# A change to a kernel

A Trainium2 kernel in raw Bass. Each change is traced through the code before it is run; then its result is given, and at the end why.

## The inputs

From the reference program:

~~~python
kernel_name = 'mk_flamingo_gated_d1_seqx_r4_6e7309'
~~~

The reference program's inputs, by name, type and shape:

~~~text
x: float32 [4, 512, 512]
ctx_2048: float32 [4, 512, 512]
mask_BxSx4224_bf0: bool [4, 512, 1056]
g_xattn: float32 [1]
g_ffn: float32 [1]
L0_xattn_wq: float32 [512, 512]
L0_xattn_wk: float32 [512, 512]
L0_xattn_wv: float32 [512, 512]
L0_xattn_wo: float32 [512, 512]
L0_ffn_up_weight: float32 [2048, 512]
L0_ffn_down_weight: float32 [512, 2048]
L0_ffn_up_scale: float32 [2048]
L0_ffn_down_scale: float32 [512]
L0_ffn_output_scale: float32 [1]
~~~

## The kernel

This version passes the check below. Parts that the changes do not touch are left out, as marked.

~~~python
from contextlib import ExitStack
import concourse.bass as bass
from concourse import mybir
F32 = mybir.dt.float32
F32R = mybir.dt.float32r
ALU = mybir.AluOpType
ACT = mybir.ActivationFunctionType
AX = mybir.AxisListType
P = 128
HI, LO = 0, 1
PASSES = ((HI, HI), (HI, LO), (LO, HI))
def gated_block(nc, x, x_turned, ctx_kv, ctx_turned, g_xattn, g_ffn, wk, wq, wv, wo, ffn_w, up_scale, down_scale,
                output_scale, out):
    BATCH, ROWS, DIM = x.shape
    HC = ffn_w.shape[0]
    HG = HC // 2
    RT = ROWS // P
    DC = DIM // P
    KEYS = ctx_kv.shape[1] + ROWS
    KC = KEYS // P
    EPS = 1e-5
# ... lines 22 to 28 stand in the diff
    PROJS_ALL = PROJS_FIRST + PROJS_BATCH * (BATCH - 1) + 2 * 4
    SPLIT = {W_K: 0, W_Q: DC, W_V: 2 * DC, W_O: 3 * DC}
    def turn0(b):
        return RT + TURNS_BATCH * b
    def proj0(b):
        return PROJS_FIRST + PROJS_BATCH * b
    row_tiles = "(r p) d -> p r d"
    x_v = x.rearrange("b (r p) d -> b p r d", p=P)
    ctx_v = ctx_kv.rearrange("b (r p) d -> b p r d", p=P)
    x_turned_v = x_turned.rearrange("b (c p) k -> b p c k", p=P)
    ctx_turned_v = ctx_turned.rearrange("b (c p) k -> b p c k", p=P)
    out_v = out.rearrange("b (r p) d -> p (b r) d", p=P)
    with ExitStack() as stack:
# ... lines 42 to 45 left out
        def sem(name):
            return stack.enter_context(nc.semaphore(name))
        A11, A12, A21, A22, S1, S2, S3, S4 = range(8)
# ... lines 49 to 51 left out
        def at(name, kb, shape, dt=F32):
            return nc.alloc_sbuf_tensor_at(name, shape, dt, offset=base + kb * KB)
        rows = at("rows", 0, [P, BATCH * RT, DIM])
        weights = at("weights", 32, [P, 4, 2, DC, DIM], F32R)
        four_x = at("four_x", 96, [P, 4, 2, DC, ROWS], F32R)
# ... lines 57 to 59 left out
        probsT = at("probsT", 160, [P, 2, KC, ROWS], F32R)
        probs = at("probs", 192, [P, RT, KEYS])
        first_normed = at("first_normed", 200, [P, RT, DIM])
        raw_ctx = at("raw_ctx", 208, [P, RT, DIM])
        normed = at("normed", 208, [P, RT, DIM])
        turned_x = at("turned_x", 208, [P, DC, ROWS])
        raw_w = at("raw_w", 216, [P, 1024])
        raw_late = at("raw_late", 204, [P, 1024])
        all_facts = at("all_facts", 216, [P, 2, ROWS])
        raw_q = at("raw_q", 120, [P, DC, ROWS])
        raw_new = at("raw_new", 152, [P, DC, ROWS])
        raw_t = at("raw_t", 176, [P, KC, ROWS])
        s3_op = at("s3_op", 216, [P, 2, 2, 2 * P], F32R)
        HALF = (slice(0, 2 * P), slice(2 * P, 4 * P))
        TOP, BOTTOM = slice(0, 2), slice(2, 4)
# ... lines 75 to 78 left out
        def q_left(i, s):
            if i == S3:
                return s3_op[:, s]
            buf, chunks, cols = {A11: (qT, TOP, 0), A12: (qT, BOTTOM, 0), A22: (qT, BOTTOM, 1), S1: (qT, TOP, 1),
                                 S2: (new_side, TOP, 0), S4: (new_side, TOP, 1)}[i]
            return buf[:, s, chunks, HALF[cols]]
        def t_place(i):
            k = (T1, T2, T3, T4).index(i)
            return slice(2 * k, 2 * k + 2)
        def key_right(i, s):
            if i in (B11, B21):
                return ctx_side[:, s, TOP if i == B11 else BOTTOM, :]
            if i == B22:
                return new_side[:, s, BOTTOM, :]
            return probsT[:, s, t_place(i), :]
        HR = 4
        hid_split = at("hid_split", 32, [P, HR, 2, ROWS], F32R)
        down_signs = at("down_signs", 48, [P, HC, DIM], F32R)
        ops_a = at("ops_a", 80, [P, 4, 2, 2, ROWS], F32R)
        ops_b = at("ops_b", 160, [P, 3, 2, 2, ROWS], F32R)
        hid1_slots = at("hid1", 112, [P, HC, ROWS])
        up_ops = at("up_ops", 144, [P, 2, 8, 2 * P], F32R)
        sums = at("sums", 184, [P, 3, ROWS])
        p1_copy, p17, p16 = (sums[:, i, :] for i in range(3))
        hid0 = at("hid0", 192, [P, HR, ROWS])
# ... lines 104 to 113 stand in the diff
            return hid1_slots[:, (q + HG) % HC, :]
        def right(i):
            return ops_a[:, i] if i < 4 else ops_b[:, i - 4]
        out_gain = sb("out_gain", [P, DIM])
        ident = sb("ident", [P, P])
        hid_gain = sb("hid_gain", [P, HC])
        stats = sb("stats", [P, RT, 6])
        mean_var = sb("mean_var", [P, RT, 2])
        var_eps = sb("var_eps", [P, RT])
        minus_half = sb("minus_half", [P, RT])
        eps = sb("eps", [P, RT])
        mean_rstd = sb("mean_rstd", [P, 2, RT])
        rstd = mean_rstd[:, 1, :]
        block_rows = nc.dram_tensor("block_rows", (BATCH, DIM, ROWS), F32).ap()
        block_rows_v = block_rows.rearrange("b (c p) k -> b p c k", p=P)
        squares_v = block_rows.rearrange("b (j a) (r i n) -> b i a r j n", a=SQ, i=P // SQ, n=SQ)
        rows_away = nc.dram_tensor("rows_away", (P, 2 * RT, DIM), F32).ap()
        row_facts = nc.dram_tensor("row_facts", (BATCH - 1, 2, RT, P), F32).ap()
# ... lines 132 to 142 left out
        ones = at("ones", 176, [P, 2 * P], mybir.dt.bfloat16)
# ... lines 144 to 156 left out
        small_in, ctx_in, out_stored = map(sem, ("small_in", "ctx_in", "out_stored"))
        x0_in = [sem(f"x0_in{i}") for i in range(RT)]
        x_in = {b: sem(f"x_in{b}") for b in range(1, BATCH)}
        wk_in = [sem(f"wk_in{i}") for i in range(DC)]
        w_in = {w: sem(f"w_in{w}") for w in (W_Q, W_V, W_O)}
        signs_in, late_in = sem("signs_in"), sem("late_in")
        means_out, facts_stored, facts_in, turned_x_in = map(sem, (
            "means_out", "facts_stored", "facts_in", "turned_x_in"))
        centred, turned_normed, next_hi, next_lo = map(sem, ("centred", "turned_normed", "next_hi", "next_lo"))
        ident_zero, ident_ready, half_ready = map(sem, ("ident_zero", "ident_ready", "half_ready"))
        tanh_done, gain_done = sem("tanh_done"), sem("gain_done")
        w_hi = sem("w_hi")
        w_ready = {w: sem(f"w_ready{w}") for w in (W_K, W_Q, W_V, W_O)}
        first_rstd = sem("first_rstd")
        turned, turn_hi, turn_lo = map(sem, ("turned", "turn_hi", "turn_lo"))
        proj_done, proj_hi, proj_lo, raw_kq = map(sem, ("proj_done", "proj_hi", "proj_lo", "raw_kq"))
        t_sums, t_hi, t_ready, s_sums, s_hi, s_ready = map(sem, (
            "t_sums", "t_hi", "t_ready", "s_sums", "s_hi", "s_ready"))
        scored, score_p1, score_c11, score_sums, max_done, exp_done = map(sem, (
            "scored", "score_p1", "score_c11", "score_sums", "max_done", "exp_done"))
        ctx_hi, ctx_ready = sem("ctx_hi"), sem("ctx_ready")
        stats_done, meanvar_done, eps_done, rstd_done, normed_done = map(sem, (
            "stats_done", "meanvar_done", "eps_done", "rstd_done", "normed_done"))
        inv_done, rowgain_done = sem("inv_done"), sem("rowgain_done")
        wo_done, attended = sem("wo_done"), sem("attended")
        signs_ready, left_ready = sem("signs_ready"), sem("left_ready")
        rows_spilled, rows_back = sem("rows_spilled"), sem("rows_back")
# ... lines 184 to 189 stand in the diff
        x_sums, x_hi, x_ready = map(sem, ("x_sums", "x_hi", "x_ready"))
        up_done, p1_out, up_sums, relu_done = map(sem, ("up_done", "p1_out", "up_sums", "relu_done"))
        hid_hi, hid_ready = sem("hid_hi"), sem("hid_ready")
        down_done, acc_out, acc_scaled, out_ready = map(sem, ("down_done", "acc_out", "acc_scaled", "out_ready"))
        odd_scaled, pool_scaled, pool_out_ready = map(sem, ("odd_scaled", "pool_scaled", "pool_out_ready"))
        last_scaled = sem("last_scaled")
        ones_ready = sem("ones_ready")
        LAST = RT * (BATCH - 1)
        LAST_DOWNS = [(q, r) for r in (0, 1) for q in (HC - 4, HC - 3, HC - 2)] + [(HC - 1, 0), (HC - 1, 1)] + [
            (q, r) for r in (2, 3) for q in (HC - 4, HC - 3, HC - 2, HC - 1)]
        PAIR_END = [(HC - 2, 0), (HC - 2, 1), (HC - 1, 0), (HC - 1, 1), (HC - 2, 2), (HC - 1, 2), (HC - 2, 3), (HC - 1, 3)]
        def accumulated(c, r):
            if c % 2:
# ... lines 203 to 210 left out
            return q // 2 + HG * (q % 2)
        def last_down(r):
            return RT * (HC * BATCH - 4) + LAST_DOWNS.index((HC - 1, r)) + 1
        AT_P1, AT_P7, AT_P6, AT_P2, AT_P5, AT_P4, AT_P3 = range(7)
        AT_P17, AT_P16, AT_C22, AT_C21, AT_C12 = range(5)
        X_ORDER = (B11, B21, B22, T1, T3, T2, T4)
        SIGNS = [("down", 0), ("down", 4), ("down", 1), ("down", 5), ("up", 0), ("up", 1)]
        LATE_DOWN = (2, 6, 3, 7)
        for i, block_index in enumerate(LATE_DOWN):
            SIGNS += [("down", block_index), ("up", i + 2)]
        SIGNS += [("up", g) for g in range(2 + len(LATE_DOWN), 2 * HG)]
        OWN_PLACE = [SIGNS.index(("down", i)) for i in LATE_DOWN[1:]]
# ... lines 223 to 228 stand in the diff
            return 4 * pair + SUM_ORDER[pair].index(i) + 1
        def right_raw(pair, i):
            b_half = raw_x[pair]
            b11, b21, b12, b22 = b_half[:, 0, 0:2, :], b_half[:, 0, 2:4, :], b_half[:, 1, 0:2, :], b_half[:, 1, 2:4, :]
            if pair == 0:
                return {B11: b11, B21: b21, B22: b22, T1: b11, T3: b12, T2: b22, T4: b21}[i]
            return {B11: b11, B21: b21, B22: b22, T1: b12, T3: normed[:, 0:2, :], T2: normed[:, 2:4, :], T4: b21}[i]
        def product_done(g, k):
            return 7 * g + k + 1
        def sum_done(g, k):
            return 5 * g + k + 1
        def x_at(pair, i):
            return 7 * pair + X_ORDER.index(i) + 1
        LAST_POOL, LAST_DVE = 0, (1, 2, 3)
        SCORE_ORDER = (A11, S3, A12, S2, S1, A22, S4)
# ... lines 244 to 250 stand in the diff
            return len(order) * b + order.index(i) + 1
        def product_scored(b, i, t):
            return 14 * b + 2 * SCORE_ORDER.index(i) + t + 1
        def score_sum(b, k, t):
            return 10 * b + 2 * k + t + 1
        def kq_out(b, e):
            return 2 * DC * b + e + 1
        def values_out(b, i):
            return 2 * DC * b + i + 1
        def tile_done(b, t):
            return RT * b + TILE_ORDER.index(t) + 1
        def turned_split(b):
# ... lines 263 to 267 left out
        def _(sp):
            def load_signs(n):
                kind, i = SIGNS[n]
                block = ffn_w[i if kind == "down" else HG + i % HG]
                if n in OWN_PLACE:
                    k = OWN_PLACE.index(n)
                    if k == 0:
                        sp.wait_ge(x_ready, 7)
                    else:
                        sp.wait_ge(signs_ready, OWN_PLACE[k - 1] + 1)
                    sp.dma_start(raw_late[:, :], block).then_inc(late_in, 16)
                else:
                    k = MAIN_PLACE.index(n)
                    if k >= 1:
                        sp.wait_ge(signs_ready, MAIN_PLACE[k - 1] + 1)
                    sp.dma_start(raw_w[:, :], block).then_inc(signs_in, 16)
# ... lines 284 to 293 left out
            sp.dma_start(raw_of[W_V], wv.rearrange(row_tiles, p=P)).then_inc(w_in[W_V], 16)
            for i, g in enumerate((g_xattn, g_ffn, output_scale)):
                sp.dma_start(gates_raw[:, i:i + 1], g.rearrange("(a n) -> a n", a=1).broadcast_to([P, 1])
                             ).then_inc(small_in, 16)
            sp.dma_start(out_gain[:, :], down_scale.rearrange("(a n) -> a n", a=1).broadcast_to([P, DIM])
                         ).then_inc(small_in, 16)
            sp.dma_start(hid_gain[:, :], up_scale).then_inc(small_in, 16)
            sp.wait_ge(w_ready[W_K], DC)
            sp.dma_start(rows[:, RT:2 * RT, :], x_v[1]).then_inc(x_in[1], 16)
            sp.wait_ge(w_ready[W_Q], DC)
            sp.dma_start(raw_of[W_O], wo.rearrange(row_tiles, p=P)).then_inc(w_in[W_O], 16)
            def store_squares(b, squares):
                sp.wait_ge(block_turned, RT * (b + 1))
# ... lines 307 to 312 stand in the diff
            def context_rows(b):
                sp.wait_ge(ctx_ready, turned_split(b) + 1)
                sp.wait_ge(t_sums, nth(T_SUMS, b, T4))
                sp.dma_start(raw_ctx[:, :, :], ctx_v[b]).then_inc(ctx_in, 16)
            def next_rows(b):
                sp.wait_ge(ctx_ready, values_split(b - 1) + 1)
                sp.dma_start(turned_x[:, :, :], x_turned_v[b]).then_inc(turned_x_in, 16)
            def next_facts(b):
                sp.wait_ge(rstd_done, b)
                sp.wait_ge(means_out, b)
                sp.dma_start(row_facts[b - 1].rearrange("s r p -> p s r"), mean_rstd[:, :, :],
                             allow_slow_non_contiguous=True).then_inc(facts_stored, 16)
                sp.wait_ge(facts_stored, 16 * b)
                sp.wait_ge(scored, product_scored(b - 1, S3, 1))
                sp.dma_start(all_facts[:, :, :], row_facts[b - 1:b].rearrange("a s r p -> a s (r p)").broadcast_to(
                    [P, 2, ROWS])).then_inc(facts_in, 16)
            for b in range(BATCH):
                context_rows(b)
                if b + 2 == BATCH:
                    sp.wait_ge(attended, 2 * RT)
                    sp.dma_start(rows_away, rows[:, 0:2 * RT, :]).then_inc(rows_spilled, 16)
                if b == 0:
# ... lines 335 to 354 stand in the diff
            for n in range(4, signs_at("down", 2)):
                load_signs(n)
            for g in (2, 3, 4):
                load_signs(signs_at("up", g) - 1)
                load_signs(signs_at("down", LATE_DOWN[g - 1]) - 1)
            store_squares(2, late_squares)
            load_signs(signs_at("up", 5) - 1)
            load_signs(signs_at("up", 6) - 1)
            sp.wait_ge(rows_spilled, 16)
            block_rows_back(2)
            load_signs(signs_at("up", 7) - 1)
            store_squares(3, late_squares)
            block_rows_back(3)
            for n in range(signs_at("up", 8) - 1, HG + 11):
                load_signs(n)
# ... lines 370 to 372 left out
            for n in range(HG + 11, HG + 13):
                load_signs(n)
            store(0)
            store(1)
            load_signs(HG + 13)
            store(2)
            store(3)
            load_signs(HG + 14)
            store(RT)
            store(RT + 1)
            load_signs(HG + 15)
# ... lines 384 to 393 left out
        def _(pool):
# ... lines 395 to 419 left out
            def weight_low(w, i):
                pool.wait_ge(w_hi, SPLIT[w] + i + 1)
                pool.tensor_tensor(weights[:, w, LO, i, :], raw_of[w][:, i, :], weights[:, w, HI, i, :].bitcast(F32),
                                   ALU.subtract).then_inc(w_ready[w], 1)
            def context_low(n):
                pool.wait_ge(ctx_hi, n + 1)
                pool.tensor_tensor(ctx_side[:, LO], raw_ctx[:, :, :], ctx_side[:, HI].bitcast(F32),
                                   ALU.subtract).then_inc(ctx_ready, 1)
# ... lines 428 to 454 left out
            def left_sums(g):
                a = up_ops[:, g % 2]
                pool.wait_ge(signs_ready, signs_at("up", g))
                pool.tensor_tensor(a[:, S3], a[:, A11].bitcast(F32), a[:, A21].bitcast(F32), ALU.subtract
                                   ).then_inc(left_ready, 1)
                pool.tensor_tensor(a[:, S1], a[:, A21].bitcast(F32), a[:, A22].bitcast(F32), ALU.add
                                   ).then_inc(left_ready, 1)
                pool.wait_ge(left_ready, 4 * g + 2)
                pool.tensor_tensor(a[:, S2], a[:, S1].bitcast(F32), a[:, A11].bitcast(F32), ALU.subtract
                                   ).then_inc(left_ready, 1)
                pool.wait_ge(left_ready, 4 * g + 3)
                pool.tensor_tensor(a[:, S4], a[:, A12].bitcast(F32), a[:, S2].bitcast(F32), ALU.subtract
# ... lines 467 to 479 left out
        def _(pe):
            def turn_job(n, tiles):
                if n >= RT:
                    pe.wait_ge(turn_lo, n - 3)
                bank = turn_bank(n)
                for k, tile in enumerate(tiles):
                    last = pe.transpose(bank[:, k * P:(k + 1) * P], tile, ident[:, :])
                last.then_inc(turned, 1)
            def cols(src):
                return [src[:, k * P:(k + 1) * P] for k in range(4)]
            def product(bank, lhs, rhs, start, stop):
                for i, (l, r) in enumerate(PASSES):
                    last = pe.matmul(bank, lhs(l), rhs(r), start=start and i == 0, stop=stop and i == 2)
                return last
            def proj_job(n, terms):
                for i, (lhs, rhs) in enumerate(terms):
# ... lines 496 to 499 left out
            def feature_major(w, e):
                return [(out_of(weights[:, w], e, c * P, (c + 1) * P), out_of(xT, c, 0, ROWS)) for c in range(DC)]
            def v_terms(r):
                return [(out_of(xT, c, r * P, (r + 1) * P), out_of(weights[:, W_V], c, 0, DIM)) for c in range(DC)]
            def attn_terms(e):
                new = [(out_of(new_side, r, e * P, (e + 1) * P), out_of(probsT, DC + r, 0, ROWS)) for r in range(RT)]
                old = [(out_of(ctx_side, r, e * P, (e + 1) * P), out_of(probsT, r, 0, ROWS)) for r in range(RT)]
                return new, old
            def score_bank(i, t):
                if i in (A11, A12):
                    return proj[:, t, :]
                return score[0 if i in (S3, A22) else 1][:, t, :]
            def score_product(b, i, t):
                for c in range(2):
                    for k, (l, r) in enumerate(PASSES):
                        last = pe.matmul(score_bank(i, t), q_left(i, l)[:, c, t * P:(t + 1) * P],
                                         key_right(SCORE_RIGHT[i], r)[:, c, :],
                                         start=i in (A11, S3, S2) and c == 0 and k == 0, stop=c == 1 and k == 2,
                                         skip_group_check=True)
                last.then_inc(scored, 1)
            def scores(b):
# ... lines 521 to 535 left out
                pe.wait_ge(s_ready, nth(S_LO, b, S2))
                for t in range(2):
                    score_product(b, S2, t)
# ... lines 539 to 543 left out
                pe.wait_ge(s_ready, nth(S_LO, b, A22))
                for t in range(2):
                    pe.wait_ge(score_sums, score_sum(b, AT_P17, t))
                    score_product(b, A22, t)
# ... lines 548 to 552 left out
            def turn_probs(b, i):
                t, side = TURN_ORDER[i]
                pe.wait_ge(exp_done, tile_done(b, t))
                turn_job(turn0(b) + i, cols(probs[:, t, side * 512:(side + 1) * 512]))
            def v_jobs(b):
                if b == 0:
                    pe.wait_ge(w_ready[W_V], DC)
                for r in range(RT):
                    if r < 2:
                        pe.wait_ge(score_c11, 2 * b + r + 1)
                    else:
                        pe.wait_ge(proj_lo, values_out(b, r - 2))
                    for i, (lhs, rhs) in enumerate(v_terms(r)):
                        last = product(proj_bank(proj0(b) + r), lhs, rhs, i == 0, i == DC - 1)
                    last.then_inc(proj_done, 1)
                    if r == 1:
                        pe.wait_ge(score_sums, 10 * (b + 1))
# ... lines 570 to 576 stand in the diff
                    for s in (HI, LO):
                        last = pe.matmul(bank, up_ops[:, g % 2, left, c * P:(c + 1) * P], right(i)[:, s, c, :],
                                         start=start and c == 0 and s == HI, stop=stop and c == 1 and s == LO,
                                         skip_group_check=True)
                last.then_inc(up_done, 1)
            def down(c, q, r):
                n = HC * c + q
                if r == 0:
                    pe.wait_ge(hid_ready, n + 1)
                if q == 0 and c == 0:
                    pe.wait_ge(attended, RT * (BATCH - 1) + r + 1)
                elif q == 0:
                    pe.wait_ge(acc_out if r % 2 else acc_scaled, 2 * (c - 1) + r // 2 + 1)
                for s in (HI, LO):
                    last = pe.matmul(wide(r), hid_split[:, n % HR, s, r * P:(r + 1) * P], down_signs[:, chunk_of(q), :],
                                     start=(q == 0 and s == HI), stop=(q == HC - 1 and s == LO))
# ... lines 593 to 595 left out
            def up_group(pair, j, piece):
# ... lines 597 to 619 left out
                up_product(g, AT_P6, c, S2, T2, True, True)
# ... lines 621 to 630 left out
                up_product(g, AT_P4, b, A22, T4, False, True)
# ... lines 632 to 637 left out
            def batch(b):
                last_batch = b + 1 == BATCH
                scores(b)
                v_jobs(b)
                n = proj0(b)
                pe.wait_ge(turn_lo, turn0(b) + RT)
                for e in range(DC):
                    new, old = attn_terms(e)
                    if e >= 1:
                        pe.wait_ge(proj_lo, values_out(b, DC + e - 2))
                    for i, (lhs, rhs) in enumerate(new):
                        if e == 0:
                            pe.wait_ge(proj_lo, values_out(b, max(i, 2)))
                        last = product(proj[:, e % 2, :], lhs, rhs, i == 0, False)
# ... lines 652 to 658 stand in the diff
                    last.then_inc(proj_done, 1)
                def out_piece(i):
                    c, r = i // RT, i % RT
                    if r == 0:
                        pe.wait_ge(proj_lo, values_out(b, DC + c))
                    if c == 0 and r == 0:
                        pe.wait_ge(score_sums, 10 * (b + 1))
                    last = product(wide(r), out_of(qT, c, r * P, (r + 1) * P),
                                   out_of(weights[:, W_O], c, 0, DIM), c == 0, c == DC - 1)
                    if c == DC - 1:
                        last.then_inc(wo_done, 1)
                    elif last_batch and c == 1 and r == RT - 1:
                        last.then_inc(half_out, 1)
# ... lines 672 to 691 left out
            def first_k_half(e, half, one_pass):
                i, (l, r) = one_pass
                cut = slice(half * 2 * P, (half + 1) * 2 * P)
# ... lines 695 to 701 left out
            PASS = list(enumerate(PASSES))
# ... lines 703 to 713 left out
            pe.wait_ge(turn_lo, 2)
# ... lines 715 to 735 left out
            pe.wait_ge(turn_lo, RT)
# ... lines 737 to 764 left out
        def _(act):
            def four(bank):
                return bank.rearrange("p (k n) -> p k n", n=P)
            def weight_high(w, i):
# ... lines 769 to 772 left out
                act.activation(weights[:, w, HI, i, :], raw_of[w][:, i, :], ACT.Copy).then_inc(w_hi, 1)
            def context_high(n):
                act.wait_ge(ctx_in, 16 * (n + 1))
                act.activation(ctx_side[:, HI], raw_ctx[:, :, :], ACT.Copy).then_inc(ctx_hi, 1)
            def turn_out(n, dst):
                act.wait_ge(turned, n + 1)
                act.activation(dst, four(turn_bank(n)), ACT.Copy).then_inc(turn_hi, 1)
            def proj_out(n, dst):
                act.wait_ge(proj_done, n + 1)
                act.activation(dst, proj_bank(n), ACT.Copy).then_inc(proj_hi, 1)
            def key_out(b, e):
                n = e if b == 0 else proj0(b - 1) + 8 + e
                act.wait_ge(proj_done, n + 1)
                act.activation(raw_new[:, e, :], proj_bank(n), ACT.Copy).then_inc(raw_kq, 1)
            def query_out(b, e):
                n = DC + e if b == 0 else proj0(b - 1) + 12 + e
                act.wait_ge(proj_done, n + 1)
                act.activation(raw_q[:, e, :], proj_bank(n), ACT.Copy, scale=SCALE).then_inc(raw_kq, 1)
            def t_high(b, i):
# ... lines 792 to 797 left out
                act.activation(key_right(i, HI), raw, ACT.Copy).then_inc(t_hi, 1)
            def s_high(b, i):
                if i == A11:
                    act.wait_ge(raw_kq, kq_out(b, DC + 1))
                    dst, raw = q_left(A11, HI), raw_a11
                elif i == A12:
                    act.wait_ge(raw_kq, kq_out(b, DC + 3))
                    dst, raw = qT[:, HI, BOTTOM, :], raw_q[:, BOTTOM, :]
                else:
                    act.wait_ge(s_sums, nth(S_SUMS, b, i))
                    dst, raw = q_left(i, HI), {S1: raw_s1, S2: raw_s2, S3: raw_s3, S4: raw_s4}[i]
                act.activation(dst, raw, ACT.Copy).then_inc(s_hi, 1)
# ... lines 810 to 825 left out
            def first_products_out(b):
                s_high(b, A12)
                s_high(b, S2)
                if b >= 2:
                    act.wait_ge(block_turned, RT * (b - 1))
                for t in range(2):
                    act.wait_ge(scored, product_scored(b, A11, t))
                    act.activation(probs[:, t, 512:1024], proj[:, t, :], ACT.Copy).then_inc(score_p1, 1)
                s_high(b, S4)
                s_high(b, S1)
                if b == 0:
                    for i in range(DC):
                        weight_high(W_V, i)
                for t in range(2):
                    act.wait_ge(scored, product_scored(b, A12, t))
                    act.activation(probs[:, t, 0:512], proj[:, t, :], ACT.Copy).then_inc(score_c11, 1)
            def exponentials(b, t):
                act.wait_ge(max_done, tile_done(b, t))
                act.activation(probs[:, t, :], probs[:, t, :], ACT.Exp,
                               bias=neg_max[:, t:t + 1], accum_out=row_sum[:, t:t + 1]).then_inc(exp_done, 1)
# ... lines 846 to 851 stand in the diff
                    act.wait_ge(late_in, 16 * (OWN_PLACE.index(n) + 1))
                else:
                    act.wait_ge(signs_in, 16 * (MAIN_PLACE.index(n) + 1))
                if kind == "down":
                    dst = down_signs[:, 2 * i:2 * i + 2, :].rearrange("p j n -> p (j n)")
                else:
                    dst = up_ops[:, i % 2, A11:A22 + 1, :].rearrange("p k n -> p (k n)")
                    if i == 0:
                        act.wait_ge(new_read, 1)
                    if i >= 2:
                        act.wait_ge(up_done, 7 * (i - 1))
                src = raw_late[:, :] if n in OWN_PLACE else raw_w[:, :]
                act.activation(dst, src, ACT.Sign).then_inc(signs_ready, 1)
            def right_high(pair, i):
# ... lines 866 to 873 left out
                act.activation(right(i)[:, HI], right_raw(pair, i), ACT.Copy).then_inc(x_hi, 1)
            def rows_out(n, r, dst):
                turn_out(n, dst[:, HI, :, r * P:(r + 1) * P])
            def batch(b):
# ... lines 878 to 880 left out
                act.wait_ge(scored, product_scored(b, A12, 1))
# ... lines 882 to 884 left out
                exponentials(b, 2)
                if last_batch:
                    take_signs(1)
                exponentials(b, 3)
                exponentials(b, 0)
                proj_out(m, new_side[:, HI, 0, :])
                exponentials(b, 1)
                if last_batch:
                    take_signs(2)
                proj_out(m + 1, new_side[:, HI, 1, :])
                for i in range(RT):
                    probs_out(b, i)
                proj_out(m + 2, new_side[:, HI, 2, :])
# ... lines 898 to 905 stand in the diff
                    proj_out(m + 5, qT[:, HI, 1, :])
                    right_high(0, B21)
                    right_high(0, B22)
                    proj_out(m + 6, qT[:, HI, 2, :])
                    right_high(0, T1)
                    take_signs(4)
                    proj_out(m + 7, qT[:, HI, 3, :])
                    right_high(0, T3)
                    right_high(0, T2)
                    right_high(0, T4)
                    take_signs(5)
                    return
                if b == 0:
# ... lines 919 to 922 left out
                for e in range(DC):
                    proj_out(m + 4 + e, qT[:, HI, e, :])
                    if e == (2 if b == 0 else 1):
                        act.wait_ge(turned_normed, b + 1)
                        act.activation(xT[:, HI], turned_x[:, :, :], ACT.Copy).then_inc(next_hi, 1)
# ... lines 928 to 953 left out
            def hidden_high(c, q):
# ... lines 955 to 959 left out
                act.activation(hid_split[:, n % HR, HI, :], src, ACT.Copy).then_inc(hid_hi, 1)
            def accumulator_out(c, r):
# ... lines 962 to 964 left out
                act.activation(scaled(c, r), wide(r), ACT.Copy).then_inc(acc_out, 1)
            def relus(pair, j):
# ... lines 967 to 972 left out
                act.activation(p1_copy, proj[:, g % 2, :], ACT.Copy).then_inc(p1_out, 1)
# ... lines 974 to 1023 left out
            act.activation(scaled(BATCH - 1, LAST_POOL), wide(LAST_POOL), ACT.Copy).then_inc(acc_out, 1)
        @block.vector
        def _(dve):
            def four(bank):
                return bank.rearrange("p (k n) -> p k n", n=P)
            def turn_out(n, dst):
                dve.wait_ge(turn_hi, n + 1)
                dve.tensor_tensor(dst(LO), four(turn_bank(n)), dst(HI).bitcast(F32), ALU.subtract
                                  ).then_inc(turn_lo, 1)
            def proj_out(b, i, dst):
                dve.wait_ge(proj_hi, values_out(b, i))
                dve.tensor_tensor(dst(LO), proj_bank(proj0(b) + i), dst(HI).bitcast(F32), ALU.subtract
# ... lines 1036 to 1040 left out
            def t_sum(b, i):
# ... lines 1042 to 1051 left out
                dve.tensor_tensor(raw_t[:, t_place(i), :], plus, minus, ALU.subtract).then_inc(t_sums, 1)
            def t_low(b, i):
                raw = raw_new[:, BOTTOM, :] if i == B22 else raw_t[:, t_place(i), :]
                dve.wait_ge(t_hi, nth(T_HI, b, i))
                dve.tensor_tensor(key_right(i, LO), raw, key_right(i, HI).bitcast(F32), ALU.subtract).then_inc(t_ready, 1)
            def s_sum(b, i):
                dst, one, op, two = {S3: (raw_s3, raw_a11, ALU.subtract, raw_a21),
                                     S2: (raw_s2, raw_a22, ALU.subtract, raw_s3),
                                     S4: (raw_s4, raw_a12, ALU.subtract, raw_s2),
# ... lines 1061 to 1064 left out
                elif i == S2:
                    dve.wait_ge(raw_kq, kq_out(b, DC + 3))
                    dve.wait_ge(s_ready, nth(S_LO, b, S3))
                elif i == S4:
                    dve.wait_ge(s_sums, nth(S_SUMS, b, S2))
                dve.tensor_tensor(dst, one, two, op).then_inc(s_sums, 1)
            def s_low(b, i):
                raw = {A11: raw_a11, A12: raw_a12, A22: raw_a22, S1: raw_s1, S2: raw_s2, S3: raw_s3, S4: raw_s4}[i]
                dve.wait_ge(s_hi, nth(S_HI, b, A12 if i == A22 else i))
                dve.tensor_tensor(q_left(i, LO), raw, q_left(i, HI).bitcast(F32), ALU.subtract).then_inc(s_ready, 1)
            def sum_scores(b, k, t):
                side = {AT_P17: NEW, AT_P16: OLD, AT_C22: NEW, AT_C21: OLD, AT_C12: NEW}[k]
                tile = t if k == AT_C12 else t + 2
                dst = probs[:, tile, side * 512:(side + 1) * 512]
                last_product = {AT_P17: S3, AT_P16: S2, AT_C22: S1, AT_C21: A22, AT_C12: S4}[k]
                bank = score[0 if k in (AT_P17, AT_C21) else 1][:, t, :]
                if k == AT_P17 and t == 0 and b >= 2:
                    dve.wait_ge(squares_out[b - 2], STORED)
                if k in (AT_P17, AT_P16):
                    plus = probs[:, t, 512:1024]
                    dve.wait_ge(score_p1, 2 * b + t + 1)
                else:
                    plus = dst
                    dve.wait_ge(score_sums, score_sum(b, {AT_C22: AT_P17, AT_C21: AT_P16, AT_C12: AT_P16}[k], t))
                dve.wait_ge(scored, product_scored(b, last_product, t))
                dve.tensor_tensor(dst, bank, plus, ALU.add).then_inc(score_sums, 1)
            def maxima(b, t):
                if t < 2:
                    dve.wait_ge(score_c11, 2 * b + t + 1)
                    dve.wait_ge(score_sums, score_sum(b, AT_C12, t))
                else:
                    dve.wait_ge(score_sums, score_sum(b, AT_C21, t - 2))
                dve.reduce_max(neg_max[:, t:t + 1], probs[:, t, :], AX.X, negate=True).then_inc(max_done, 1)
# ... lines 1098 to 1103 stand in the diff
                t_sum(b, T2)
                t_sum(b, T4)
                t_low(b, T3)
            def queries(b):
                s_sum(b, S3)
                s_low(b, A11)
                s_low(b, S3)
                t_low(b, T1)
                t_low(b, T2)
                s_sum(b, S2)
                s_sum(b, S4)
                s_low(b, A12)
                s_low(b, S2)
# ... lines 1117 to 1120 left out
                s_low(b, A22)
# ... lines 1122 to 1133 left out
            def norm_turned(b):
                dve.wait_ge(facts_in, 16 * b)
                dve.wait_ge(turned_x_in, 16 * b)
                dve.tensor_tensor(turned_x[:, :, :], turned_x[:, :, :],
                                  all_facts[:, 0:1, :].broadcast_to([P, DC, ROWS]), ALU.subtract).then_inc(centred, 1)
                dve.wait_ge(centred, b)
                dve.tensor_tensor(turned_x[:, :, :], turned_x[:, :, :],
                                  all_facts[:, 1:2, :].broadcast_to([P, DC, ROWS]), ALU.mult).then_inc(turned_normed, 1)
            def next_rows_low(b):
                dve.wait_ge(next_hi, b)
                dve.tensor_tensor(xT[:, LO], turned_x[:, :, :], xT[:, HI].bitcast(F32), ALU.subtract
# ... lines 1145 to 1148 left out
                    dve.wait_ge(facts_stored, 16 * (n - 1))
                dve.tensor_copy(mean_rstd[:, 0, :], mean_var[:, :, 0]).then_inc(means_out, 1)
            def block_row_stats(f, tiles=RT):
                for t in range(f, f + tiles):
                    dve.bn_stats(block_stats[:, t % RT, :], rows[:, t, :]).then_inc(block_stats_done, 1)
            def block_row_moments(n):
                dve.wait_ge(block_stats_done, RT * n + RT)
                for r in range(RT):
                    dve.bn_aggr(block_mean_var[:, r, :], block_stats[:, r, :]).then_inc(block_moments, 1)
            def turn_squares(f, tile_normed, squares):
                dve.wait_ge(block_rstd_done, f // RT + 1)
                dve.tensor_scalar(tile_normed, rows[:, f, :], block_mean_var[:, f % RT, 0:1],
                                  block_rstd[:, f % RT:f % RT + 1], ALU.subtract, ALU.mult).then_inc(block_normed, 1)
# ... lines 1162 to 1168 stand in the diff
                if f == 3 * RT:
                    dve.wait_ge(squares_out[2], STORED)
                turn_squares(f, late_normed[:, f % 2, :], late_squares[:, f % RT, :])
            def right_sum(pair, i):
                b_half = raw_x[pair]
                b11, b21, b12, b22 = b_half[:, 0, 0:2, :], b_half[:, 0, 2:4, :], b_half[:, 1, 0:2, :], b_half[:, 1, 2:4, :]
                t1, t2 = right_raw(pair, T1), right_raw(pair, T2)
                plus, minus = {T1: (b12, b11), T3: (b22, b12), T2: (b22, t1), T4: (b21, t2)}[i]
                if i == SUM_ORDER[pair][0]:
                    dve.wait_ge(block_in[2 * pair], 16)
                    dve.wait_ge(block_in[2 * pair + 1], 16)
                if i == T1 and pair == 0:
                    dve.wait_ge(x_ready, x_at(pair, B11))
# ... lines 1182 to 1188 left out
                dve.tensor_tensor(right_raw(pair, i), plus, minus, ALU.subtract).then_inc(x_sums, 1)
            def right_low(pair, i):
                dve.wait_ge(x_hi, x_at(pair, i))
                dve.tensor_tensor(right(i)[:, LO], right_raw(pair, i), right(i)[:, HI].bitcast(F32), ALU.subtract
# ... lines 1193 to 1200 left out
            def batch(b):
                last_batch = b + 1 == BATCH
                queries(b)
                if b == 0:
                    dve.wait_ge(x_in[1], 16)
                    norm_stats(RT, 1)
                sum_scores(b, AT_C22, 0)
                if b == 0:
                    norm_stats(RT + 1, 1)
                sum_scores(b, AT_C22, 1)
                if b == 0:
                    norm_stats(RT + 2, 1)
                sum_scores(b, AT_C21, 0)
                maxima(b, 2)
# ... lines 1215 to 1221 stand in the diff
                if b == 0:
                    norm_stats(RT + 3, 1)
                    norm_moments(1)
                    means(1)
                proj_out(b, 1, chunk(new_side, 1))
                for i in range(RT):
# ... lines 1228 to 1235 stand in the diff
                if b == 0:
                    dve.wait_ge(tanh_done, 1)
                dve.tensor_scalar(row_gain[:, :], row_inv[:, :], gates[:, 0:1], None, ALU.mult
                                  ).then_inc(rowgain_done, 1)
                if b in (1, 2):
                    block_row_stats(RT * (b - 1))
                    block_row_moments(b - 1)
                if last_batch:
                    block_row_stats(2 * RT)
                    block_row_moments(2)
                    proj_out(b, 4, chunk(qT, 0))
                    right_low(0, B11)
                    proj_out(b, 5, chunk(qT, 1))
# ... lines 1249 to 1286 left out
            def first_weight_low(w, i):
                dve.wait_ge(w_hi, SPLIT[w] + i + 1)
                dve.tensor_tensor(weights[:, w, LO, i, :], raw_of[w][:, i, :], weights[:, w, HI, i, :].bitcast(F32),
                                  ALU.subtract).then_inc(w_ready[w], 1)
            def first_norm(r):
                dve.wait_ge(first_rstd, r + 1)
                dve.tensor_scalar(first_normed[:, r, :], rows[:, r, :], mean_var[:, r, 0:1], rstd[:, r:r + 1],
                                  ALU.subtract, ALU.mult).then_inc(normed_done, 1)
# ... lines 1295 to 1310 left out
            dve.tensor_tensor(ctx_side[:, LO], raw_ctx[:, :, :], ctx_side[:, HI].bitcast(F32), ALU.subtract
# ... lines 1312 to 1326 left out
            def hidden_low(c, q):
# ... lines 1328 to 1330 left out
                dve.tensor_tensor(hid_split[:, n % HR, LO, :], src, hid_split[:, n % HR, HI, :].bitcast(F32),
                                  ALU.subtract).then_inc(hid_ready, 1)
# ... lines 1333 to 1470 left out
def kernel(**inputs):
# ... lines 1472 to 1476 left out
    for name, a in laid_out(inputs).items():
        arrays[f"in_{name}"] = a
        args.append(nc.dram_tensor(f"in_{name}", a.shape, _mybir.dt.from_np(a.dtype), kind="ExternalInput").ap())
    shape = inputs['x'].shape
    args.append(nc.dram_tensor("result", tuple(shape), _mybir.dt.float32, kind="ExternalOutput").ap())
# ... lines 1482 to 1484 left out
~~~

## The check

Each version is built for the chip and then run in the instruction-level simulator with its race detector on. The run must end, and the outputs must be finite and agree with the reference within bounds. A version can fail by a data race, a semaphore race, a deadlock, NaN or inf, wrong values, a read of memory that it has not written, or a refusal by the build. The simulator fills memory that was never written with NaN and refuses most reads of bytes that still belong to an earlier tile. The race detector takes semaphore waits and drains, with what follows from them, as order. Queue order serves between TensorE's matmuls and transposes, except in the row-tile case below; on another engine it does not order a compute instruction's write after an earlier compute instruction's read, whatever the distance. It also counts as data races, when nothing orders them, two engines on one PSUM bank and 32-partition quadrant, reads included; two matmuls from different row tiles of one tiling mode into one bank and quadrant; and two Pool instructions in which different Q7 cores both read or both write the same 16 partitions, the cores being counted from each operand's start partition. A wait on an engine's compute instruction covers its earlier compute instructions. Most reads of SBUF or PSUM bytes last written under another tensor's name are refused, padding included.

## Change 1, to the kernel above

~~~diff
--- before.py
+++ after.py
@@ -22,7 +22,7 @@
     SCALE = float(DIM) ** -0.5
     assert RT == 4 and DC == 4 and KC == 8 and HC == 16 and BATCH == 4
     W_O, W_K, W_Q, W_V = range(4)
-    TURNS_BATCH = 2 * RT
+    TURNS_BATCH = 2 * RT - 2
     TURNS_ALL = RT + TURNS_BATCH * BATCH
     PROJS_FIRST = 2 * DC
     PROJS_BATCH = 4 * 4
@@ -104,10 +104,16 @@
         raw_x = [at("raw_x0", 192, [P, 2, DC, ROWS]), at("raw_x1", 0, [P, 2, DC, ROWS])]
         scaled_all = at("scaled", 200, [P, RT, DIM])
         SQ = 32
+        SQUARED = (2, 3)
         pair_normed = at("pair_normed", 192, [P, RT, DIM])
         pair_squares = at("pair_squares", 200, [P, RT, DIM])
         late_normed = at("late_normed", 200, [P, 2, DIM])
         late_squares = normed
+        probs_squares = at("probs_squares", 164, [P, len(SQUARED), ROWS])
+        squares_placed = at("squares_placed", 176, [P, KC, ROWS])
+        probs_rows = nc.dram_tensor("probs_rows", (BATCH, len(SQUARED), ROWS, P), F32).ap()
+        probs_rows_v = probs_rows.rearrange("b t (c p) q -> b t p c q", p=P)
+        probs_squares_v = probs_rows.rearrange("b t (j n) (i a) -> b t i n j a", n=SQ, a=SQ)
         def scaled(c, r):
             return normed[:, r, :] if c == 1 else scaled_all[:, r, :]
         def hid1(q):
@@ -184,6 +190,8 @@
         block_stats_done, block_moments, block_eps, block_rstd_done = map(sem, (
             "block_stats_done", "block_moments", "block_eps", "block_rstd_done"))
         block_normed, block_turned = sem("block_normed"), sem("block_turned")
+        probs_squared, probs_out_done, placed, placed_hi, placed_lo = map(sem, (
+            "probs_squared", "probs_out_done", "placed", "placed_hi", "placed_lo"))
         squares_out = [sem(f"squares_out{f}") for f in range(BATCH)]
         block_in = [sem(f"block_in{b}") for b in range(BATCH)]
         new_read, half_out = sem("new_read"), sem("half_out")
@@ -223,6 +231,7 @@
         MAIN_PLACE = [n for n in range(len(SIGNS)) if n not in OWN_PLACE]
         def signs_at(kind, i):
             return SIGNS.index((kind, i)) + 1
+        PLACED = (slice(None), slice(0, RT), slice(SQUARED[0] * P, (SQUARED[1] + 1) * P))
         STORED = 16 * (P // SQ)
         SUM_ORDER = ((T1, T3, T2, T4), (T3, T1, T2, T4))
         def summed(pair, i):
@@ -244,7 +253,7 @@
         SCORE_RIGHT = {A11: B11, S3: T3, A12: B21, S2: T2, S1: T1, A22: T4, S4: B22}
         TILE_ORDER = (2, 3, 0, 1)
         OLD, NEW = 0, 1
-        TURN_ORDER = ((2, NEW), (3, NEW), (0, NEW), (1, NEW), (2, OLD), (3, OLD), (0, OLD), (1, OLD))
+        TURN_ORDER = ((2, NEW), (3, NEW), (0, NEW), (1, NEW), (0, OLD), (1, OLD))
         T_SUMS, T_HI, T_LO = (T1, T3, T2, T4), (T1, T3, T2, T4, B22), (T3, T1, T2, T4, B22)
         S_SUMS, S_HI, S_LO = (S3, S2, S4, S1), (A11, S3, A12, S2, S4, S1), (A11, S3, A12, S2, S1, A22, S4)
         def nth(order, b, i):
@@ -307,6 +316,16 @@
                 for i in range(P // SQ):
                     sp.dma_start(squares_v[b, i], squares[i * SQ:(i + 1) * SQ].rearrange(
                         "a r (j n) -> a r j n", n=SQ)).then_inc(squares_out[b], 16)
+            def place_squares(b):
+                for k, t in enumerate(SQUARED):
+                    sp.wait_ge(probs_squared, len(SQUARED) * b + k + 1)
+                    for i in range(P // SQ):
+                        sp.dma_start(probs_squares_v[b, k, i], probs_squares[i * SQ:(i + 1) * SQ, k].rearrange(
+                            "n (j a) -> n j a", a=SQ)).then_inc(probs_out_done, 16)
+                sp.wait_ge(scored, product_scored(b, A22, 1))
+                for k, t in enumerate(SQUARED):
+                    sp.wait_ge(probs_out_done, STORED * len(SQUARED) * (b + 1))
+                    sp.dma_start(squares_placed[:, 0:RT, t * P:(t + 1) * P], probs_rows_v[b, k]).then_inc(placed, 16)
             def block_rows_back(b):
                 sp.wait_ge(squares_out[b], STORED)
                 sp.dma_start(raw_x[b // 2][:, b % 2], block_rows_v[b]).then_inc(block_in[b], 16)
@@ -335,20 +354,24 @@
                     sp.wait_ge(w_ready[W_V], DC)
                     sp.dma_start(rows[:, 3 * RT:4 * RT, :], x_v[3]).then_inc(x_in[3], 16)
                     next_rows(1)
+                    place_squares(0)
                     next_facts(1)
                     sp.wait_ge(w_ready[W_O], DC)
                     sp.dma_start(rows[:, 2 * RT:3 * RT, :], x_v[2]).then_inc(x_in[2], 16)
                 elif b + 1 < BATCH:
                     next_facts(b + 1)
                     next_rows(b + 1)
+                    place_squares(b)
                 if b + 1 < BATCH:
                     sp.wait_ge(next_lo, b + 1)
                     sp.dma_start(raw_ctx[:, :, :], ctx_turned_v[b + 1]).then_inc(ctx_in, 16)
                 if b in (1, 2):
                     store_squares(b - 1, pair_squares)
             sp.wait_ge(scored, product_scored(BATCH - 1, S3, 1))
-            for n in range(4):
+            for n in range(3):
                 load_signs(n)
+            place_squares(BATCH - 1)
+            load_signs(3)
             sp.wait_ge(turned, TURNS_ALL)
             block_rows_back(0)
             block_rows_back(1)
@@ -570,7 +593,7 @@
                         for i in range(RT):
                             turn_probs(b, i)
                     if r == 3:
-                        for i in range(RT, 2 * RT):
+                        for i in range(RT, TURNS_BATCH):
                             turn_probs(b, i)
             def up_product(g, k, bank, left, i, start, stop):
                 for c in range(2):
@@ -652,7 +675,8 @@
                     if last_batch and e == DC - 1:
                         last.then_inc(new_read, 1)
                     if e == 0:
-                        pe.wait_ge(turn_lo, turn0(b) + 2 * RT)
+                        pe.wait_ge(turn_lo, turn0(b) + TURNS_BATCH)
+                        pe.wait_ge(placed_lo, b + 1)
                         pe.wait_ge(ctx_ready, values_split(b) + 1)
                     for i, (lhs, rhs) in enumerate(old):
                         last = product(proj[:, e % 2, :], lhs, rhs, False, i == RT - 1)
@@ -846,6 +870,9 @@
             def probs_out(b, i):
                 t, side = TURN_ORDER[i]
                 turn_out(turn0(b) + i, probsT[:, HI, 4 * side:4 * side + 4, t * P:(t + 1) * P])
+            def placed_out(b):
+                act.wait_ge(placed, 16 * len(SQUARED) * (b + 1))
+                act.activation(probsT[:, HI][PLACED], squares_placed[PLACED], ACT.Copy).then_inc(placed_hi, 1)
             def take_signs(n):
                 kind, i = SIGNS[n]
                 if n in OWN_PLACE:
@@ -898,8 +925,10 @@
                 if last_batch:
                     take_signs(3)
                 proj_out(m + 3, new_side[:, HI, 3, :])
-                for i in range(RT, 2 * RT):
+                act.wait_ge(probs_out_done, STORED * len(SQUARED) * (b + 1))
+                for i in range(RT, TURNS_BATCH):
                     probs_out(b, i)
+                placed_out(b)
                 if last_batch:
                     proj_out(m + 4, qT[:, HI, 0, :])
                     right_high(0, B11)
@@ -1098,6 +1127,15 @@
             def probs_out(b, i):
                 t, side = TURN_ORDER[i]
                 turn_out(turn0(b) + i, lambda s: probsT[:, s, 4 * side:4 * side + 4, t * P:(t + 1) * P])
+            def square_probs(b, k):
+                dve.wait_ge(exp_done, tile_done(b, SQUARED[k]))
+                if k == 0:
+                    dve.wait_ge(scored, product_scored(b, S2, 1))
+                dve.transpose(probs_squares[:, k, :], probs[:, SQUARED[k], 0:ROWS]).then_inc(probs_squared, 1)
+            def placed_low(b):
+                dve.wait_ge(placed_hi, b + 1)
+                dve.tensor_tensor(probsT[:, LO][PLACED], squares_placed[PLACED], probsT[:, HI][PLACED].bitcast(F32),
+                                  ALU.subtract).then_inc(placed_lo, 1)
             def keys(b):
                 t_sum(b, T1)
                 t_sum(b, T3)
@@ -1162,7 +1200,7 @@
                 dve.wait_ge(block_normed, f + 1)
                 dve.transpose(squares, tile_normed).then_inc(block_turned, 1)
             def turn_pair_squares(b):
-                dve.wait_ge(turned, turn0(b + 1) + 2 * RT)
+                dve.wait_ge(turned, turn0(b + 1) + TURNS_BATCH)
                 for r in range(RT):
                     turn_squares(RT * b + r, pair_normed[:, r, :], pair_squares[:, r, :])
             def turn_late_squares(f):
@@ -1215,7 +1253,9 @@
                 sum_scores(b, AT_C21, 1)
                 sum_scores(b, AT_C12, 0)
                 maxima(b, 3)
+                square_probs(b, 0)
                 maxima(b, 0)
+                square_probs(b, 1)
                 sum_scores(b, AT_C12, 1)
                 maxima(b, 1)
                 proj_out(b, 0, chunk(new_side, 0))
@@ -1228,8 +1268,9 @@
                     probs_out(b, i)
                 proj_out(b, 2, chunk(new_side, 2))
                 proj_out(b, 3, chunk(new_side, 3))
-                for i in range(RT, 2 * RT):
+                for i in range(RT, TURNS_BATCH):
                     probs_out(b, i)
+                placed_low(b)
                 dve.wait_ge(exp_done, RT * b + RT)
                 dve.reciprocal(row_inv[:, :], row_sum[:, :]).then_inc(inv_done, 1)
                 dve.wait_ge(inv_done, b + 1)
~~~

### Trace

1. Hunks in order.
- `TURNS_BATCH` 8→6, so `turn0(b)=4+6b` and `TURNS_ALL=28`.
- New: `SQUARED`, `probs_squares` (164 KB), `squares_placed` (176 KB), DRAM `probs_rows` and two views.
- Five semaphores, `PLACED`, a six-entry `TURN_ORDER`.
- SP: `place_squares` and its calls; `load_signs(3)` moved behind one.
- PE: second turn loop shortened; `placed_lo` wait.
- ACT: `placed_out` and a `probs_out_done` wait.
- DVE: `square_probs`, `placed_low`, new counts.

2. Bytes. `probsT` is 2·8·512·4 = 32 KB, 160–192: HI 160–176, LO 176–192, 2 KB per chunk. `probs_squares` takes 4 KB, 164–168 = HI chunks 2,3. `squares_placed` takes 176–192 = LO exactly; only chunks 0–3, columns 256–511 are used. Both names end inside the old region, so no space is added.

3. Index map. A DVE transpose works in 32×32 blocks, as the Trainium skill says on VectorE's transpose paths. So `probs_squares[32i+n, k, 32j+a] = probs[32i+a, t, 32j+n]`. `probs_squares_v` has order `i n j a` over keys `(j n)` and queries `(i a)`, which stores key 32j+n, query 32i+a. For i=0, n=5, j=15, a=31: key 485, query 31, correct. The read back as `p c q` gives key c·128+p at chunk c, query q, into columns 256–383 (t=2) or 384–511 (t=3). That equals what the removed turns wrote. The source is columns 0:512, the OLD side, matching the removed `(2, OLD)`, `(3, OLD)`.

4. Does `square_probs` overwrite a live operand? HI chunks 2,3 hold T2 (`t_place`: k=1). T2 is used only with S2. `dve.wait_ge(scored, product_scored(b, S2, 1))` stands before k=0, and k=1 follows it on the queue. The DVE's own earlier read of T2 HI in `t_low` is ordered by `t_ready`, the PE product and `scored`. ACT's T2 write is in the same chain. Closed.

5. Does the placing DMA overwrite one? LO chunks 0–3 hold T1 and T2, used by S1 and S2. The order is A11, S3, A12, S2, S1, A22, S4, and SP waits for A22's second product, so both are read. `raw_t` bytes of T1 and T2 were read by `t_high` and `t_low` before those products. The positions of `raw_s1`–`raw_s4` are left out; they cannot lie on live T1/T2 LO chunks.

6. Counts. Each tile takes 4 store DMAs, so 8·16 = 128 per batch. `STORED * len(SQUARED)` = 64·2 = 128: b=0 128, b=1 256, b=3 512. Only the complete total meets either wait. This respects the skill's rule that intermediate DMA semaphore values tell nothing about landed bytes. `placed` is 32(b+1), also a full total. `probs_squared` is 2b+1, 2b+2.

7. ACT writes HI chunks 0–3, columns 0–255 in the two OLD `probs_out`, on `probs_squares` bytes. The `probs_out_done` wait before that loop means the DMAs have finished reading. The NEW turns write chunks 4–7, 168–176, clear of it. `placed_out` writes columns 256–511 after the same wait, so PE later reads all of HI chunks 2,3 under the name `probsT`.

8. `placed_low` reads `squares_placed` and writes the same addresses as `probsT[:, LO]`, element on element. ACT's read of those bytes is ended by `placed_hi`. Names: the DMA wrote them as `squares_placed`, and the DVE's intervening LO turns on chunks 0–3 cover only columns 0–255. Both SBUF inputs start at partition 0. Output and HI are F32R, written by compute engines. PE waits `placed_lo, b + 1` before the old terms, which implies `placed_hi`.

9. Who overwrites `probs` tiles 2,3 after the DVE's transpose read? Next batch's `sum_scores` is on the DVE, where the queue gives no order. A chain exists: `probs_squared` → SP → `placed` → ACT → `placed_hi` → the DVE's wait in `placed_low`. `pair_squares` at 200 comes by `turn_pair_squares`, whose call is left out. Its wait for all six turns of batch b+1 alone would not cover the transpose; a call anywhere behind `placed_low` is covered. For the last batch, SP's DMA into `raw_x0` follows SP's own `probs_squared` 8 wait.

10. Turn counts. ACT and DVE each make 6 increments per batch: indices 4–9, 10–15, 16–21, 22–27, total 28. `turn_bank` is left out; the `n - 3` wait implies reuse after four. Six is not a multiple of four, so would batch 1 starting at index 10 on another bank matter? The first turn loop stands behind `score_sums, 10*(b+1)`, freeing all score banks at once, and its four jobs touch every bank of a four-cycle. Any rotation is served. Other left-out uses of `2 * RT` cannot be checked.

11. Deadlock, b=0. DVE order: max 2, max 3, square(0) waiting for exp 2, max 0, square(1) waiting for exp 3. Exp 3 needs max 3, already issued. SP waits at `place_squares(0)` before `next_facts(1)`; the squares and A22 do not need the facts. ACT and DVE need `placed` only after the turns.

12. Deadlock, b=3. SP loads 0, 1, 2; load 2 needs `take_signs(1)`, which follows exp 2. Then `place_squares(3)` needs exp 3, S2 and A22, none behind sign 3. `take_signs(3)` needs load 3, which needs `take_signs(2)` and the placement; ACT reaches `placed_out` later. No cycle. For b=2, SP first waits `attended` 8, belonging to batch 1.

13. Next batch's `raw_t` and T writes on `probsT` follow PE's old products, which now also stand behind `placed_lo`.

14. Weighing: no printed fault survives. The riskiest access is the DVE write into HI chunks 2,3, closed by the `scored` wait for S2; next is in-place `placed_low`, closed by `placed_hi`. The remaining risk is in left-out lines (bank choice, the `turn_pair_squares` call). The forecast is that the version passes.

Verdict before the run: it passes the check (chance of passing: 82 in 100).

### Result

The version passed the check.

## Why change 1 passed

A near version failed with a data race:

~~~text
RaceCondition: Single-core race (core 0)
WRITE(probsT_52) without proper synchronization with prior op READ(probs_squares_79) that updates probs_out_done to 16, but this WRITE only waited on probs_out_done >= 0. The prior op is SDMA packets on HWDGE queue of SP (qSPDynamicHW) engines 0,1,2,3,4,5,6,7,8,9,10,11,12,13,14,15 (#21 on engine 0).
Prior Instruction I-113 :  SP DMACopy wait:S[probs_squared]>=1 out=[dt.float32@probs_rows_set:[[128, 32], [4096, 16], [1, 32]]] in=[dt.float32@probs_squares_79_set:[[1024, 32], [32, 16], [1, 32]]] queue=qSPDynamicHW mode=Copy oob_is_err=True cce_op=AluOpType.bypass single_packet=False ant_dge_precooked=True  update:S[probs_out_done]+=16
[cut]
~~~

From that version to this one:

~~~diff
--- before.py
+++ after.py
@@ -926,4 +926,5 @@
                     take_signs(3)
                 proj_out(m + 3, new_side[:, HI, 3, :])
+                act.wait_ge(probs_out_done, STORED * len(SQUARED) * (b + 1))
                 for i in range(RT, TURNS_BATCH):
                     probs_out(b, i)
~~~

The riskiest spot is the store of the transposed blocks. `probs_squares` sits at 164 KB for 4 KB, which is `probsT` HI chunks 2 and 3. The four SP DMAs per tile read it, while ACT's two OLD `probs_out` turns write HI chunks 0 to 3, columns 0 to 255, across the same bytes.

In this version `act.wait_ge(probs_out_done, STORED * len(SQUARED) * (b + 1))` stands before that loop. `STORED` is 64, so the wait is for 128 in batch 0: all eight DMAs have finished. Only the full sum is awaited, which agrees with the Trainium skill's rule on DMA semaphores.

The near version lacks exactly this line. Its message names READ(`probs_squares_79`) by I-113 against WRITE(`probsT_52`), which "only waited on probs_out_done >= 0". The writing instruction is not printed; likely it is ACT's first OLD turn. Without the line, ACT's next wait in this chain is `placed` inside `placed_out`, which comes after both OLD turns. SP's own `probs_out_done` wait orders its placing DMAs, not ACT's two OLD turns.

The rule is from the check: a compute instruction's write after an SP DMA's read of the same bytes needs a semaphore path. No chip run is shown, but a DMA reading while ACT overwrites its source could store wrong probabilities.

The trace in hindsight. The forecast was right. Step 7 decided it: it names the overlap of the OLD turns with `probs_squares` and the `probs_out_done` wait that the near version lacks; step 6 gives the right total, 128(b+1). One claim is false: step 9 says that the wait for all six turns of batch b+1 alone would not cover the transpose. PE starts those turns only after `pe.wait_ge(score_sums, 10 * (b + 1))`, and the tenth sum, `sum_scores(b, AT_C12, 1)`, stands behind both `square_probs` calls on the DVE; a wait on a compute instruction covers the earlier compute instructions of its engine, so the `turned` wait does cover the transposes. Step 10 rested on the left-out `turn_bank`, and step 5 on the unseen places of `raw_s1` to `raw_s4`. The pass settles these doubts for the simulator only.

To carry over. When a new staging buffer is laid over part of a live tensor and a DMA reads it out, check that each later compute instruction that writes those bytes under the old name is ordered after that DMA's full completion, by its own engine's wait or through a chain of waits, before the first write and not only before the data's return.
